# A change to a kernel

A Trainium2 kernel in raw Bass. Each change is traced through the code before it is run; then its result is given, and at the end why.

## The inputs

The reference program's inputs, by name, type and shape:

~~~text
x: float32 [32, 128, 128]
ctx_1024: float32 [32, 128, 128]
L0_xattn_Wq: float32 [128, 128]
L0_xattn_Wk: float32 [128, 128]
L0_xattn_Wv: float32 [128, 128]
L0_xattn_gru_wih: float32 [384, 128]
L0_xattn_gru_whh: float32 [384, 128]
L0_xattn_gru_bih: float32 [384]
L0_xattn_gru_bhh: float32 [384]
L0_xattn_slot_norm_w: float32 [128]
L0_xattn_input_norm_w: float32 [128]
L0_ffn_Wg: float32 [128, 8]
L0_ffn_W1: float32 [8, 128, 512]
L0_ffn_b1: float32 [8, 512]
L0_ffn_W2: float32 [8, 512, 128]
L0_ffn_b2: float32 [8, 128]
~~~

## The kernel

This version passes the check below. Parts that the changes do not touch are left out, as marked.

~~~python
from contextlib import ExitStack
import concourse.bass as bass
from concourse import mybir
F32 = mybir.dt.float32
F32R = mybir.dt.float32r
BF16 = mybir.dt.bfloat16
U32 = mybir.dt.uint32
I32 = mybir.dt.int32
ALU = mybir.AluOpType
ACT = mybir.ActivationFunctionType
AX = mybir.AxisListType
P = 128
def xattn_moe_kernel(nc, x, ctx, proj, gru, columns, Wg, W1, b1, W2, b2, out):
    B, S, D = x.shape
    E, _, F = W1.shape
    TOP = 2
    T = B * S
    CAP = 2 * TOP * T // E
    NTOK = T // P
    GB = 4
    NG = B // GB
    LANES = 4
    ROUNDS = NG // LANES
    ITERS = 3
    GW = GB * S
    FC = F // P
    TILES = TOP * T // P + E - 1
    NJ = TILES + TILES % 2
    SCALE = float(D) ** -0.5
    LOG_P = P.bit_length() - 1
    INVALID = 16384.0
    ln_dram = nc.dram_tensor("ln_rows", [T, D], F32, kind="Internal").ap()
    y_dram = nc.dram_tensor("expert_rows", [TOP * T, D], F32, kind="Internal").ap()
    bias_dram = nc.dram_tensor("bias_parts", [3, E * D], BF16, kind="Internal").ap()
# ... lines 35 to 37 left out
    with ExitStack() as stack:
        def sb(name, shape, dt=F32):
            return stack.enter_context(nc.sbuf_tensor(name, shape, dt))
        def psum(name):
            return stack.enter_context(nc.psum_tensor(name, [P, 512], F32))
        def sem(name):
            return stack.enter_context(nc.semaphore(name))
        def lane_sems(name):
            return [sem(f"{name}{l}") for l in range(LANES)]
# ... lines 47 to 49 left out
        before = sb("before", [P, P], BF16)
        neg_half = sb("neg_half", [P, GB])
        proj_in = sb("proj_in", [P, 3, D])
        gru_in = sb("gru_in", [P, 2, 3, D])
        col_in = sb("col_in", [P, 8])
        wkq = sb("wkq", [P, D])
        wvT = sb("wvT", [P, D])
        gru_hi = sb("gru_hi", [P, 2, 3, D], F32R)
        gru_lo = sb("gru_lo", [P, 2, 3, D], F32R)
        WIH, WHH = 0, 1
        bias_rz = sb("bias_rz", [P, 2])
        bias_hn = sb("bias_hn", [P, 1])
        slot_scale = sb("slot_scale", [P, 1])
# ... lines 63 to 75 left out
        prob = [sb(f"prob{l}", [P, GB, S]) for l in range(LANES)]
        tr = [sb(f"tr{l}", [P, GB, S]) for l in range(LANES)]
        tz = [sb(f"tz{l}", [P, GB, S]) for l in range(LANES)]
        hn = [sb(f"hn{l}", [P, GB, S]) for l in range(LANES)]
        kq = [sb(f"kq{l}", [P, GB, P]) for l in range(LANES)]
        v = [sb(f"v{l}", [P, GB, D + 1]) for l in range(LANES)]
        rms = [sb(f"rms{l}", [P, GB]) for l in range(LANES)]
        peak = [sb(f"peak{l}", [P, GB]) for l in range(LANES)]
        uT, h_hi, h_lo, u_hi, u_lo = (
            [sb(f"{name}{l}", [P, GB, S], dt) for l in range(2)] * 2
            for name, dt in (("uT", F32), ("h_hi", F32R), ("h_lo", F32R), ("u_hi", F32R), ("u_lo", F32R)))
        zsum = [sb(f"zsum{l}", [P, GB]) for l in range(LANES)]
        zinv = [sb(f"zinv{l}", [P, GB]) for l in range(LANES)]
# ... lines 89 to 99 left out
        NP = TOP * NTOK
# ... lines 101 to 105 left out
        restart = sb("restart", [P, E, NTOK])
        at = sb("at", [P, TOP, NTOK])
        mask = sb("mask", [P, TOP, E, NTOK], BF16)
        either = sb("either", [P, E, NTOK], BF16)
# ... lines 110 to 141 left out
        exp2 = sb("exp2", [P, NTOK])
        gate = [sb(f"gate{c}", [P, NTOK]) for c in range(TOP)]
        gsum = sb("gsum", [P, NTOK])
        denom = sb("denom", [P, NTOK])
        RB = 4
        from_col = [sb(f"from_col{b}", [P, 1], U32) for b in range(RB)]
        to_col = [sb(f"to_col{b}", [P, 1], U32) for b in range(RB)]
        rows = [sb(f"rows{b}", [P, D]) for b in range(RB)]
        results = [sb(f"results{b}", [P, D]) for b in range(RB)]
        rowsT = [sb(f"rowsT{b}", [P, P]) for b in range(2)]
        hiddenT = tz[0:2]
        lane_bank = [psum(f"lane_bank{l}") for l in range(LANES)]
        bank_rz, bank_last, bank_hn, bank_xn = (psum(f"bank_{n}") for n in ("rz", "last", "hn", "xn"))
        bank_rows = lane_bank[2:4]
        bank_out = lane_bank[0:2]
        bank_hid = [bank_rz, bank_last]
        s_ident, s_const = sem("ident_set"), sem("const_set")
        s_wload, s_gload, s_wmoe, s_bload = sem("w_loaded"), sem("gru_w_loaded"), sem("moe_w_loaded"), sem("bias_loaded")
        s_wp, s_we = sem("w_product"), sem("w_evacuated")
        s_bcol = sem("bias_columns")
        s_bpart, s_bstore, s_brow, s_bzero = (sem("bias_part"), sem("bias_parts_stored"),
                                             sem("bias_rows_loaded"), sem("bias_rows_zeroed"))
        s_iota, s_iotaf = sem("iotas"), sem("iotas_float")
        s_route, s_mask, s_count = sem("routing_step"), sem("mask"), sem("counts")
        s_hott, s_hot, s_hotv, s_far, s_intile, s_hotrow, s_hotuse, s_table, s_texp = (
            sem(n) for n in ("tile_one_hots", "tile_values", "row_values", "row_distances", "row_in_tile", "row_one_hots", "one_hots_used", "table", "tile_expert"))
        s_shift, s_gexp = sem("logits_shifted"), sem("gate_exps")
        s_gate = sem("gates_step")
# ... lines 170 to 189 left out
        s_pk, s_sub, s_exp, s_zs, s_zi, s_at = (
            sem(n) for n in ("peak", "scores_shifted", "exp", "exp_sum", "exp_inverse", "attn"))
        s_ase, s_ai, s_u, s_un, s_uT, s_uTe = (
            sem(n) for n in ("attn_sum_copied", "attn_inverse", "update_product",
                                   "update_normed", "update_turned", "update_copied"))
        s_R, s_HN, s_Z, s_XN, s_tr, s_hn, s_tz = (
            sem(n) for n in ("r_product", "hn_product", "z_product", "xn_product", "r_tanh", "hn_copied",
                                   "z_tanh"))
        s_hhi, s_hlo, s_ulo = sem("h_high_part"), sem("h_low_part"), sem("update_low_part")
        s_rh, s_npre, s_n, s_hmn, s_zh = (
            sem(n) for n in ("r_times_hn", "n_sum", "n_tanh", "h_minus_n", "z_times"))
# ... lines 201 to 204 left out
        def nth(l, n):
            return LANES * n + l + 1
        def wait_h(eng, l, n):
            if n % ITERS == 0:
                eng.wait_ge(s_h0, nth(l, n // ITERS))
            else:
                eng.wait_ge(s_h, nth(l, n - 1))
        ITER = ["score", "attend", "gates", "update"]
        CYCLE = len(ITER) * ITERS + 1
        LEAD_IN = 3
        SLOTS = LEAD_IN + CYCLE * ROUNDS + LANES
        def slots_of(r):
            start = LEAD_IN + CYCLE * r
            last = r == ROUNDS - 1
            yield "measure", 0, start - (7 if r else 3)
            yield "square", 0, start - 3
            yield "context", 0, start - (3 if r else 2)
            yield "norm", 0, start - 2
            yield "project", 0, start - (2 if r else 1)
            yield "begin", 0, start - (1 if r else 2)
            for i in range(ITERS):
                for k, stage in enumerate(ITER):
                    yield stage, ITERS * r + i, start + len(ITER) * i + k
            yield "finish", 0, start + CYCLE - 1
            yield "weigh", 0, start + CYCLE - 1 + (0 if last else 2)
            yield "route", 0, start + CYCLE - 1 + (1 if last else 7)
            yield "choose", 0, start + CYCLE - 1 + (1 if last else 8)
        plan = {}
        for l in range(LANES):
            for r in range(ROUNDS):
                for stage, n, at_ in slots_of(r):
                    assert (l + at_, stage) not in plan
                    plan[l + at_, stage] = (l, r, n)
        def at_slot(slot):
            return {stage: lrn for (t, stage), lrn in plan.items() if t == slot}
        def num(q, w):
            return q * RB + w
        def turn_of(q, w):
            return q + w // RB
        def wait_pos(eng, s, value):
            if not isinstance(value, int) or value > 0:
                eng.wait_ge(s, value)
        LEAD = 4
        def run_tiles(eng, step):
            last_q = (TILES - 1 - LEAD) // RB
            def plain(j):
                step(j // RB, j % RB, lambda k: 0 <= j + k < TILES)
            for j in range(RB):
                plain(j)
            with eng.Fori(1, last_q) as q:
                for w in range(RB):
                    step(q, w, lambda k: True)
            for j in range(RB * last_q, TILES + 1):
                plain(j)
        def group(t, g):
            return t[:, GB * g:GB * g + GB, :]
        def product_of(l, b):
            at = (D + 1) * (b % 3)
            return (lane_bank[l] if b < 3 else bank_last)[:, at:at + D + 1]
        block = stack.enter_context(nc.Block())
        @block.sync
        def _(sp):
            sp.dma_start(proj_in[:, :, :], proj).then_inc(s_wload, 16)
            sp.dma_start(col_in[:, :], columns).then_inc(s_wload, 16)
            sp.dma_start(group(x2, 0), x_g[0]).then_inc(s_xload[0], 16)
            sp.dma_start(c_in[0][:, :, :], ctx_g[0]).then_inc(s_cload[0], 16)
            sp.dma_start(gru_in[:, :, :, :], gru).then_inc(s_gload, 16)
            for l in range(1, LANES):
                sp.dma_start(group(x2, l), x_g[l]).then_inc(s_xload[l], 16)
                sp.dma_start(c_in[l][:, :, :], ctx_g[l]).then_inc(s_cload[l], 16)
            sp.dma_start(wg_sb[:, :], Wg).then_inc(s_wmoe, 16)
            sp.dma_start(w1_sb[:, :, 0:F], W1.rearrange("e d f -> d e f")).then_inc(s_wmoe, 16)
            sp.dma_start(w1_sb[:, :, F:], b1).then_inc(s_wmoe, 16)
            sp.dma_start(w2_sb[:, :, :, :], W2.rearrange("e (c p) d -> p e c d", p=P)).then_inc(s_wmoe, 16)
            sp.dma_start(b_in[:, :], b2.rearrange("e (q n) -> (e q) n", q=P // E)).then_inc(s_bload, 16)
            sp.wait_ge(s_bpart, 5)
            for k in range(3):
                sp.dma_start(bias_dram[k, :].rearrange("(p n) -> p n", p=P), b_parts[:, k, :]).then_inc(s_bstore, 16)
            sp.wait_ge(s_bstore, 48)
            sp.wait_ge(s_bzero, 1)
            sp.dma_start(b_rows[0:3, :], bias_dram).then_inc(s_brow, 16)
            for slot in range(SLOTS):
                now = at_slot(slot)
                if "route" in now:
                    l, r, _ = now["route"]
                    sp.wait_ge(s_fln, nth(l, r))
                    sp.dma_start(ln_g[LANES * r + l], work[l][:, :, :]).then_inc(s_fst_[l], 16)
                if "begin" in now:
                    l, r, _ = now["begin"]
                    if r + 1 < ROUNDS:
                        g = LANES * (r + 1) + l
                        sp.wait_ge(s_cn, nth(l, r))
                        sp.dma_start(c_in[l][:, :, :], ctx_g[g]).then_inc(s_cload[l], 16)
                        sp.wait_ge(s_xst, nth(l, r))
                        sp.dma_start(group(x2, g), x_g[g]).then_inc(s_xload[l], 16)
            for b in range(RB):
                sp.wait_ge(s_back[b], 16 * len(range(b, TILES, RB)))
            y_c = y_dram.rearrange("(c k b s) d -> c k s b d", c=TOP, b=GB, s=P)
            out_g = out.rearrange("(g b) s d -> g s b d", b=GB)
            def load_results(k):
                if k >= LANES:
                    sp.wait_ge(s_both, k - LANES + 1)
                sp.dma_start(v[k % LANES][:, :, 0:D], y_c[0, k]).then_inc(s_yload[k % LANES], 16)
                sp.dma_start(c_in[k % LANES][:, :, :], y_c[1, k]).then_inc(s_yload[k % LANES], 16)
            for k in range(LANES):
                load_results(k)
            for k in range(NG):
                sp.wait_ge(s_both, k + 1)
                sp.dma_start(out_g[k], group(x2, k)).then_inc(s_out, 16)
                if k + LANES < NG:
                    load_results(k + LANES)
            sp.wait_ge(s_out, 16 * NG)
        @block.tensor
        def _(pe):
            pe.wait_ge(s_wload, 32)
            pe.matmul(bank_rz[:, 0:P], proj_in[:, 0, :], proj_in[:, 1, :], start=True, stop=True).then_inc(s_wp, 1)
            pe.wait_ge(s_ident, 2)
            def turn(bank, src):
                for b in range(GB):
                    last = pe.transpose(bank[:, b * P:(b + 1) * P], src[:, b, :], ident[:, :])
                return last
            def gate_product(bank, side, gate, hi, lo, start, stop):
                pe.matmul(bank[:, :], gru_hi[:, side, gate, :], hi[:, :, :],
                          start=start, stop=False)
                pe.matmul(bank[:, :], gru_lo[:, side, gate, :], hi[:, :, :],
                          start=False, stop=False)
                return pe.matmul(bank[:, :], gru_hi[:, side, gate, :], lo[:, :, :],
                                 start=False, stop=stop)
            def turn_context(l, r):
                pe.wait_ge(s_cn, nth(l, r))
                if r:
                    pe.wait_ge(s_uTe, nth(l, ITERS * r - 1))
                turn(lane_bank[l], work[l]).then_inc(s_cT, 1)
            def turn_x(l, r):
                pe.wait_ge(s_xn_, nth(l, r))
                if r:
                    pe.wait_ge(s_x2, nth(l, r - 1))
                    turn(lane_bank[l], work[l]).then_inc(s_xT, 1)
                else:
                    if l:
                        pe.wait_ge(s_h0, l)
                    turn(bank_hn, uT[l]).then_inc(s_xT, 1)
            def project_kq(l, r, _):
                pe.wait_ge(s_cTe, nth(l, r))
                pe.wait_ge(s_we, 3)
                pe.matmul(lane_bank[l][:, :], wkq[:, :], prob[l][:, :, :], start=True, stop=True)\
                    .then_inc(s_kq, 1)
            for slot in range(SLOTS):
                now = at_slot(slot)
                score, attend, gates = now.get("score"), now.get("attend"), now.get("gates")
                context, project, begin = now.get("context"), now.get("project"), now.get("begin")
                finish, route = now.get("finish"), now.get("route")
                if finish:
                    l, r, _ = finish
                    pe.wait_ge(s_h, nth(l, ITERS * r + ITERS - 1))
                    if r + 1 < ROUNDS:
                        pe.wait_ge(s_ve, nth(l, r + 1))
                    turn(lane_bank[l], hT[l]).then_inc(s_hf, 1)
                if project and not project[1]:
                    project_kq(*project)
                if gates:
                    l, _, n = gates
                    if l or n:
                        pe.wait_ge(s_tz, nth(l, n) - 1)
                    if n == 0:
                        pe.wait_ge(s_we, 6)
                        pe.wait_ge(s_h0, LANES)
                    pe.wait_ge(s_hlo, nth(l, n))
                    gate_product(bank_rz, WHH, 0, h_hi[l], h_lo[l], start=True, stop=False)
                if score:
                    l, _, n = score
                    pe.wait_ge(s_sq, nth(l, n))
                    for b in range(GB):
                        last = pe.matmul(lane_bank[l][:, b:b + 1], work[l][:, b, :], ones_col[:, :],
                                         start=True, stop=True)
                    last.then_inc(s_ssq, 1)
                if begin and not begin[1]:
                    turn_x(*begin[0:2])
                if context and not context[1]:
                    turn_context(*context[0:2])
                if gates:
                    l, _, n = gates
                    pe.wait_ge(s_ulo, nth(l, n))
                    gate_product(bank_rz, WIH, 0, u_hi[l], u_lo[l], start=False, stop=True)\
                        .then_inc(s_R, 1)
                if project and project[1]:
                    project_kq(*project)
                if score:
                    l, _, n = score
                    pe.wait_ge(s_ms, nth(l, n))
                    for b in range(GB):
                        last = pe.matmul(lane_bank[l][:, b * P:(b + 1) * P], hT[l][:, b, :], kq[l][:, b, :],
                                         start=True, stop=True)
                    last.then_inc(s_sc, 1)
                if attend:
                    l, _, n = attend
                    pe.wait_ge(s_at, nth(l, n))
                    if l or n:
                        pe.wait_ge(s_un, nth(l, n) - 1)
                    for b in range(GB):
                        last = pe.matmul(product_of(l, b), prob[l][:, b, :], v[l][:, b, :], start=True, stop=True)
                    last.then_inc(s_u, 1)
                if gates:
                    l, _, n = gates
                    if l or n:
                        pe.wait_ge(s_hn, nth(l, n) - 1)
                    gate_product(bank_hn, WHH, 2, h_hi[l], h_lo[l], start=True, stop=True)\
                        .then_inc(s_HN, 1)
                if route:
                    l, r, _ = route
                    pe.wait_ge(s_fln, nth(l, r))
                    turn(lane_bank[l], work[l]).then_inc(s_fT, 1)
                if context and context[1]:
                    turn_context(*context[0:2])
                if project:
                    l, r, _ = project
                    pe.wait_ge(s_kqe, nth(l, r))
                    for b in range(GB):
                        last = pe.matmul(lane_bank[l][:, b * D:(b + 1) * D], prob[l][:, b, :], wvT[:, :],
                                         start=True, stop=True)
                    last.then_inc(s_v, 1)
                if begin and begin[1]:
                    turn_x(*begin[0:2])
                if score:
                    l, _, n = score
                    pe.wait_ge(s_scs, nth(l, n))
                    turn(lane_bank[l], work[l]).then_inc(s_scT, 1)
                if gates:
                    l, _, n = gates
                    pe.wait_ge(s_tr, nth(l, n))
                    gate_product(bank_rz, WHH, 1, h_hi[l], h_lo[l], start=True, stop=False)
                if attend:
                    l, _, n = attend
                    pe.wait_ge(s_un, nth(l, n))
                    turn(lane_bank[l], work[l]).then_inc(s_uT, 1)
                if gates:
                    l, _, n = gates
                    gate_product(bank_rz, WIH, 1, u_hi[l], u_lo[l], start=False, stop=True)\
                        .then_inc(s_Z, 1)
                if route:
                    l, r, _ = route
                    pe.wait_ge(s_fTe, nth(l, r))
                    pe.wait_ge(s_wmoe, 64)
                    for b in range(GB):
                        last = pe.matmul(lane_bank[l][:, b * E:(b + 1) * E], prob[l][:, b, :], wg_sb[:, :],
                                         start=True, stop=True)
                    last.then_inc(s_lg, 1)
                if gates:
                    l, _, n = gates
                    if l or n:
                        pe.wait_ge(s_npre, nth(l, n) - 1)
                    gate_product(bank_xn, WIH, 2, u_hi[l], u_lo[l], start=True, stop=True)\
                        .then_inc(s_XN, 1)
            pe.wait_ge(s_const, 2)
            pe.wait_ge(s_mask, 3)
            for counted, bank in ((either, bank_hid[0]), (mask[:, 0], bank_xn)):
                pe.matmul(bank[:, 0:E * NTOK], before[:, :], counted[:, :, :], start=True, stop=True)
                pe.matmul(bank[:, E * NTOK:2 * E * NTOK], ones_bf[:, :], counted[:, :, :],
                          start=True, stop=True).then_inc(s_count, 1)
            table = bank_hn[:, 0:2 * NJ]
            pe.wait_ge(s_iotaf, 5)
            pe.matmul(table, zero_bf[:, 0:P], zero_bf[:, :], start=True, stop=False).then_inc(s_hotuse, 2)
            with pe.Fori(0, NP // 16) as q:
                for b in range(2):
# ... lines 469 to 471 left out
                    for i in range(8):
                        last = pe.matmul(table, hot_row[b][:, i, :], hot_value[b][:, i, :],
                                         start=False, stop=False)
                    last.then_inc(s_hotuse, 1)
            pe.matmul(table, zero_bf[:, 0:P], zero_bf[:, :], start=False, stop=True).then_inc(s_table, 1)
            pe.wait_ge(s_brow, 16)
            pe.wait_ge(s_texp, 1)
            def turn_rows(q, w):
                pe.wait_ge(s_rows[w % RB], 16 * (turn_of(q, w) + 1))
                wait_pos(pe, s_xe, num(q, w) - 1)
                pe.transpose(bank_rows[w % 2][:, 0:P], rows[w % RB][:, :], ident[:, :]).then_inc(s_xp, 1)
            def first_layer(q, w):
                pe.wait_ge(s_w1, num(q, w) + 1)
                pe.wait_ge(s_xe, num(q, w) + 1)
                wait_pos(pe, s_ge, num(q, w) - 1)
                for c in range(FC):
                    last = pe.matmul(bank_hid[w % 2][:, c * P:(c + 1) * P], w1_now[w % 2][:, c * P:(c + 1) * P],
                                     rowsT[w % 2][:, :], start=True, stop=True)
                last.then_inc(s_hp, 1)
            def second_layer(q, w):
                e = pe.value_load(tile_expert[0:1, bass.ds(num(q, w), 1)], min_val=0, max_val=E - 1)
                pe.wait_ge(s_ge, num(q, w) + 1)
                wait_pos(pe, s_ye, num(q, w) - 1)
                pe.matmul(bank_out[w % 2][:, 0:D], ones_bf[:, :], b_rows[:, bass.ds(e * D, D)],
                          start=True, stop=False)
                for c in range(FC):
                    last = pe.matmul(bank_out[w % 2][:, 0:D], hiddenT[w % 2][:, c, :],
                                     w2_flat[:, bass.ds(e * F + c * D, D)], start=False, stop=(c == FC - 1))
                last.then_inc(s_yp, 1)
            turn_rows(0, 0)
            turn_rows(0, 1)
            first_layer(0, 0)
            def pe_step(q, w, has):
                if has(1):
                    first_layer(q, w + 1)
                if has(2):
                    turn_rows(q, w + 2)
                if has(0):
                    second_layer(q, w)
            run_tiles(pe, pe_step)
        @block.scalar
        def _(act):
            def copy_context(l, r):
                act.wait_ge(s_cT, nth(l, r))
                act.activation(prob[l][:, :, :], lane_bank[l][:, :], ACT.Copy).then_inc(s_cTe, 1)
            def copy_x(l, r):
                act.wait_ge(s_xT, nth(l, r))
                act.activation(hT[l][:, :, :], (lane_bank[l] if r else bank_hn)[:, :], ACT.Copy).then_inc(s_h0, 1)
            def copy_kq(l, r, _):
                act.wait_ge(s_kq, nth(l, r))
                act.wait_ge(s_bcol, 3)
                act.activation(kq[l][:, :, :], lane_bank[l][:, :], ACT.Copy, scale=slot_scale[:, :])\
                    .then_inc(s_kqe, 1)
            for slot in range(SLOTS):
                now = at_slot(slot)
                score, attend, gates, update = (now.get(k) for k in ITER)
                context, project, begin = now.get("context"), now.get("project"), now.get("begin")
                square, route = now.get("square"), now.get("route")
                if score:
                    l, r, n = score
                    wait_h(act, l, n)
                    if r and n == ITERS * r + 2:
                        act.wait_ge(s_fst_[l], 16 * r)
                    act.activation(work[l][:, :, :], hT[l][:, :, :], ACT.Square).then_inc(s_sq, 1)
                if attend:
                    l, _, n = attend
                    wait_h(act, l, n)
                    if nth(l, n) > 2:
                        act.wait_ge(s_Z, nth(l, n) - 2)
                    act.activation(h_hi[l][:, :, :], hT[l][:, :, :], ACT.Copy).then_inc(s_hhi, 1)
                if square:
                    l, r, _ = square
                    act.wait_ge(s_cload[l], 16 * (r + 1))
                    for b in range(GB):
                        last = act.activation(prob[l][:, b, :], c_in[l][:, b, :], ACT.Square,
                                              accum_out=csum[l][:, b:b + 1])
                    last.then_inc(s_csq, 1)
                if project and not project[1]:
                    copy_kq(*project)
                if begin and not begin[1]:
                    copy_x(*begin[0:2])
                if context and not context[1]:
                    copy_context(*context[0:2])
                if update:
                    l, _, n = update
                    act.wait_ge(s_npre, nth(l, n))
                    act.activation(tr[l][:, :, :], tr[l][:, :, :], ACT.Tanh, bias=col_in[:, 2:3])\
                        .then_inc(s_n, 1)
                if project and project[1]:
                    copy_kq(*project)
                if gates:
                    l, _, n = gates
                    act.wait_ge(s_R, nth(l, n))
                    if n == 0:
                        act.wait_ge(s_bcol, 3)
                    act.activation(tr[l][:, :, :], bank_rz[:, :], ACT.Tanh, bias=bias_rz[:, 0:1], scale=0.5)\
                        .then_inc(s_tr, 1)
                    act.wait_ge(s_HN, nth(l, n))
                    act.activation(hn[l][:, :, :], bank_hn[:, :], ACT.Identity, bias=bias_hn[:, :])\
                        .then_inc(s_hn, 1)
                if context and context[1]:
                    copy_context(*context[0:2])
                if begin and begin[1]:
                    copy_x(*begin[0:2])
                if project:
                    l, r, _ = project
                    act.wait_ge(s_v, nth(l, r))
                    act.activation(v[l][:, :, 0:D], lane_bank[l][:, :].rearrange("p (b d) -> p b d", b=GB), ACT.Copy)\
                        .then_inc(s_ve, 1)
                if route:
                    l, r, _ = route
                    act.wait_ge(s_fT, nth(l, r))
                    act.activation(prob[l][:, :, :], lane_bank[l][:, :], ACT.Copy).then_inc(s_fTe, 1)
                if attend:
                    l, _, n = attend
                    act.wait_ge(s_uT, nth(l, n))
                    act.activation(uT[l][:, :, :], lane_bank[l][:, :], ACT.Copy)
                    if nth(l, n) > 2:
                        act.wait_ge(s_XN, nth(l, n) - 2)
                    act.activation(u_hi[l][:, :, :], lane_bank[l][:, :], ACT.Copy)\
                        .then_inc(s_uTe, 1)
                if score:
                    l, _, n = score
                    act.wait_ge(s_sub, nth(l, n))
                    act.activation(prob[l][:, :, :], prob[l][:, :, :], ACT.Exp).then_inc(s_exp, 1)
                if gates:
                    l, _, n = gates
                    act.wait_ge(s_Z, nth(l, n))
                    act.activation(tz[l][:, :, :], bank_rz[:, :], ACT.Tanh, bias=bias_rz[:, 1:2], scale=0.5)\
                        .then_inc(s_tz, 1)
            act.wait_ge(s_shift, 2)
            act.activation(exps[:, :, :], exps[:, :, :], ACT.Exp).then_inc(s_gexp, 1)
            act.activation(exp2[:, :], exp2[:, :], ACT.Exp).then_inc(s_gexp, 1)
            for k in range(NP // 8):
                act.wait_ge(s_hott, k + 1)
                act.wait_ge(s_hotuse, k + 1)
                act.activation(hot_value[k % 2][:, :, NJ:2 * NJ], hot_tile[k % 2][:, :, :], ACT.Copy,
                               scale=row_f[:, :]).then_inc(s_hotv, 1)
            def copy_rows(q, w):
                act.wait_ge(s_xp, num(q, w) + 1)
                wait_pos(act, s_hp, num(q, w) - 1)
                act.activation(rowsT[w % 2][:, :], bank_rows[w % 2][:, 0:P], ACT.Copy).then_inc(s_xe, 1)
            def gelu(q, w):
                act.wait_ge(s_hp, num(q, w) + 1)
                wait_pos(act, s_yp, num(q, w) - 1)
                for c in range(FC):
                    last = act.activation(hiddenT[w % 2][:, c, :], bank_hid[w % 2][:, c * P:(c + 1) * P], ACT.Gelu,
                                          bias=w1_now[w % 2][:, F + c:F + c + 1])
                last.then_inc(s_ge, 1)
            copy_rows(0, 0)
            copy_rows(0, 1)
            def act_step(q, w, has):
                if has(0):
                    gelu(q, w)
                if has(2):
                    copy_rows(q, w + 2)
            run_tiles(act, act_step)
        @block.vector
        def _(dve):
            def spread(column):
                return column[:, :].unsqueeze(2).to_broadcast([P, GB, P])
            def bank3(bank):
                return bank[:, :].rearrange("p (b s) -> p b s", b=GB)
            def first3(l):
                return lane_bank[l][:, 0:3 * (D + 1)].rearrange("p (b d) -> p b d", b=3)
            dve.wait_ge(s_wload, 32)
            dve.tensor_tensor(bias_rz[:, :], col_in[:, 0:2], col_in[:, 3:5], ALU.add).then_inc(s_we, 1)
            dve.wait_ge(s_we, 1)
            dve.tensor_scalar(bias_rz[:, :], bias_rz[:, :], 0.5, None, ALU.mult).then_inc(s_bcol, 1)
            dve.tensor_scalar(bias_hn[:, :], col_in[:, 5:6], 0.5, None, ALU.mult).then_inc(s_bcol, 1)
            dve.tensor_scalar(slot_scale[:, :], col_in[:, 6:7], SCALE, None, ALU.mult).then_inc(s_bcol, 1)
            dve.tensor_scalar(wvT[:, :], proj_in[:, 2, :], col_in[:, 7:8], None, ALU.mult).then_inc(s_we, 1)
            dve.wait_ge(s_wp, 1)
            dve.tensor_scalar(wkq[:, :], bank_rz[:, 0:P], col_in[:, 7:8], None, ALU.mult).then_inc(s_we, 1)
            dve.wait_ge(s_gload, 16)
            dve.tensor_scalar(gru_in[:, WHH, 2, :], gru_in[:, WHH, 2, :], 0.5, None, ALU.mult).then_inc(s_we, 1)
            dve.wait_ge(s_we, 4)
            dve.tensor_copy(gru_hi[:, :, :, :], gru_in[:, :, :, :]).then_inc(s_we, 1)
            dve.wait_ge(s_we, 5)
            dve.tensor_tensor(gru_lo[:, :, :, :], gru_in[:, :, :, :], gru_hi[:, :, :, :].bitcast(F32),
                              ALU.subtract).then_inc(s_we, 1)
            def bias_parts():
                dve.wait_ge(s_bload, 16)
                dve.tensor_copy(b_parts[:, 0, :], b_in[:, :]).then_inc(s_bpart, 1)
                dve.wait_ge(s_bpart, 1)
                dve.tensor_tensor(b_rest[:, 0, :], b_in[:, :], b_parts[:, 0, :], ALU.subtract).then_inc(s_bpart, 1)
                dve.wait_ge(s_bpart, 2)
                dve.tensor_copy(b_parts[:, 1, :], b_rest[:, 0, :]).then_inc(s_bpart, 1)
                dve.wait_ge(s_bpart, 3)
                dve.tensor_tensor(b_rest[:, 1, :], b_rest[:, 0, :], b_parts[:, 1, :], ALU.subtract)\
                    .then_inc(s_bpart, 1)
                dve.wait_ge(s_bpart, 4)
                dve.tensor_copy(b_parts[:, 2, :], b_rest[:, 1, :]).then_inc(s_bpart, 1)
            def moments_of(g, l, times, st, mo, ve):
                for b in range(GB):
                    last = dve.bn_stats(stats[l][:, b, :], x2[:, GB * g + b, :])
                last.then_inc(st, 1)
                dve.wait_ge(st, times)
                for b in range(GB):
                    last = dve.bn_aggr(moments[l][:, b, :], stats[l][:, b, :])
                last.then_inc(mo, 1)
                dve.wait_ge(mo, times)
                dve.tensor_scalar(rstd[l][:, :], moments[l][:, :, 1], 1e-5, None, ALU.add).then_inc(ve, 1)
            def normed(g, l, to, done):
                for b in range(GB):
                    last = dve.tensor_scalar(to[:, b, :], x2[:, GB * g + b, :], moments[l][:, b, 0:1],
                                             rstd[l][:, b:b + 1], ALU.subtract, ALU.mult)
                last.then_inc(done, 1)
            def norm_x2(l, r, _):
                dve.wait_ge(s_frs, nth(l, r))
                dve.wait_ge(s_uT, nth(l, ITERS * (r + 1) + (-1 if r + 1 == ROUNDS else 1)))
                normed(LANES * r + l, l, work[l], s_fln)
            def mean_square(l, r, _):
                dve.wait_ge(s_csq, nth(l, r))
                dve.tensor_scalar(crms[l][:, :], csum[l][:, :], 1.0 / D, 1e-6, ALU.mult, ALU.add)\
                    .then_inc(s_cms, 1)
            def measure_x(l, r, _):
                dve.wait_ge(s_xload[l], 16 * (r + 1))
                moments_of(LANES * r + l, l, nth(l, r), s_xst, s_xmo, s_xve)
            def norm_x(l, r, _):
                dve.wait_ge(s_xrs, nth(l, r))
                if r:
                    dve.wait_ge(s_cT, nth(l, r))
                elif l >= 2:
                    dve.wait_ge(s_xT, l - 1)
                normed(LANES * r + l, l, work[l] if r else uT[l], s_xn_)
            def choose_experts(l, r, _):
                g = LANES * r + l
                dve.wait_ge(s_lg, nth(l, r))
                dve.tensor_copy(group(logits, g),
                                lane_bank[l][:, 0:GB * E].rearrange("p (b e) -> p b e", b=GB))\
                    .then_inc(s_lge, 1)
                dve.wait_ge(s_lge, nth(l, r))
# ... lines 705 to 711 left out
                last.then_inc(s_topi, 1)
            for slot in range(SLOTS):
                now = at_slot(slot)
                score, attend, update = now.get("score"), now.get("attend"), now.get("update")
                measure, square, context = now.get("measure"), now.get("square"), now.get("context")
                norm, finish, weigh = now.get("norm"), now.get("finish"), now.get("weigh")
                route, choose = now.get("route"), now.get("choose")
                if slot == 6:
                    bias_parts()
                if square and square[1]:
                    mean_square(*square)
                if attend:
                    l, _, n = attend
                    dve.wait_ge(s_exp, nth(l, n))
                    dve.tensor_reduce(zsum[l][:, :], prob[l][:, :, :], AX.X, ALU.add).then_inc(s_zs, 1)
                    dve.wait_ge(s_zs, nth(l, n))
                    dve.reciprocal(zinv[l][:, :], zsum[l][:, :]).then_inc(s_zi, 1)
                if finish:
                    l, r, _ = finish
                    xg = group(x2, LANES * r + l)
                    dve.wait_ge(s_hf, nth(l, r))
                    dve.tensor_tensor(xg, bank3(lane_bank[l]), xg, ALU.add).then_inc(s_x2, 1)
                if update:
                    l, _, n = update
                    dve.wait_ge(s_tr, nth(l, n))
                    dve.wait_ge(s_hn, nth(l, n))
                    dve.scalar_tensor_tensor(tr[l][:, :, :], tr[l][:, :, :], 1.0, hn[l][:, :, :],
                                             ALU.add, ALU.mult).then_inc(s_rh, 1)
                if score:
                    l, _, n = score
                    dve.wait_ge(s_ssq, nth(l, n))
                    dve.tensor_scalar(rms[l][:, :], lane_bank[l][:, 0:GB], 1.0 / D, 1e-6, ALU.mult, ALU.add)\
                        .then_inc(s_ms, 1)
                if update:
# ... lines 746 to 775 left out
                if attend:
# ... lines 777 to 786 left out
                    dve.tensor_scalar(work[l][:, 3, :], product_of(l, 3)[:, 0:D], ainv[l][:, 3:4], None, ALU.mult)\
                        .then_inc(s_un, 1)
                if score:
                    l, _, n = score
                    dve.wait_ge(s_scT, nth(l, n))
                    dve.tensor_reduce(peak[l][:, :], bank3(lane_bank[l]), AX.X, ALU.max).then_inc(s_pk, 1)
                    dve.wait_ge(s_pk, nth(l, n))
                    dve.tensor_tensor(prob[l][:, :, :], bank3(lane_bank[l]), spread(peak[l]), ALU.subtract)\
                        .then_inc(s_sub, 1)
                if update:
                    l, _, n = update
                    dve.wait_ge(s_hmn, nth(l, n))
                    dve.wait_ge(s_tz, nth(l, n))
                    dve.scalar_tensor_tensor(hn[l][:, :, :], tz[l][:, :, :], 1.0, hn[l][:, :, :],
                                             ALU.add, ALU.mult).then_inc(s_zh, 1)
                    dve.wait_ge(s_zh, nth(l, n))
                    dve.scalar_tensor_tensor(hT[l][:, :, :], hn[l][:, :, :], 0.5, tr[l][:, :, :],
                                             ALU.mult, ALU.add).then_inc(s_h, 1)
                if norm and norm[1]:
                    norm_x(*norm)
# ... lines 807 to 809 left out
            def link(ins):
                steps[0] += 1
                ins.then_inc(s_route, 1)
                dve.wait_ge(s_route, steps[0])
            def per_token(t):
                return t.unsqueeze(1).to_broadcast([P, E, NTOK])
            def per_expert(t):
                return t.unsqueeze(2).to_broadcast([P, E, NTOK])
# ... lines 818 to 829 left out
            def places(to, running, bank):
                in_tile_count = bank[:, 0:E * NTOK].rearrange("p (e t) -> p e t", e=E)
                total = bank[:, E * NTOK:2 * E * NTOK]
                link(dve.tensor_tensor_scan(running.rearrange("p e t -> p (e t)"),
                                            restart[:, :, :].rearrange("p e t -> p (e t)"), total, 0.0,
                                            ALU.mult, ALU.add))
                link(dve.tensor_tensor(to, running, total.rearrange("p (e t) -> p e t", e=E), ALU.subtract))
                link(dve.tensor_tensor(to, to, in_tile_count, ALU.add))
            def pick(to, of):
                link(dve.tensor_tensor(picked[:, :, :, :], of, mask[:, :, :, :], ALU.mult))
                link(dve.tensor_reduce(to, picked[:, :, :, :].rearrange("p c e t -> p c t e"), AX.X, ALU.add))
# ... lines 841 to 856 left out
            with dve.Fori(0, NP // 16) as q:
                for b in range(2):
# ... lines 859 to 867 left out
                    dve.tensor_tensor(hot_value[b][:, :, 0:NJ], hot_tile[b][:, :, :],
                                      iota_b[:, bass.ds(16 * q + 8 * b + 1, 8)].unsqueeze(2)
                                      .to_broadcast([P, 8, NJ]), ALU.mult).then_inc(s_hot, 1)
            dve.tensor_tensor(ended[:, :, :], tile_end[0:1, :].unsqueeze(1).to_broadcast([1, NJ, E]),
                              iota_f[0:1, 0:NJ].unsqueeze(2).to_broadcast([1, NJ, E]), ALU.is_le)\
# ... lines 873 to 887 left out
            def from_column(q, w):
                if not (isinstance(q, int) and turn_of(q, w) == 0):
                    dve.wait_ge(s_rows[w % RB], 16 * turn_of(q, w))
                dve.tensor_copy(from_col[w % RB][:, :], from_rows[:, bass.ds(num(q, w), 1)]).then_inc(s_fcol, 1)
            def to_column(q, w):
                if not (isinstance(q, int) and turn_of(q, w) == 0):
                    dve.wait_ge(s_back[w % RB], 16 * turn_of(q, w))
                dve.tensor_copy(to_col[w % RB][:, :], to_rows[:, bass.ds(num(q, w), 1)]).then_inc(s_tcol, 1)
            def copy_w1(q, w):
                e = dve.value_load(tile_expert[0:1, bass.ds(num(q, w), 1)], min_val=0, max_val=E - 1)
                wait_pos(dve, s_ge, num(q, w) - 1)
                wait_pos(dve, s_hp, num(q, w) - 1)
                dve.tensor_copy(w1_now[w % 2][:, :], w1_flat[:, bass.ds(e * (F + FC), F + FC)]).then_inc(s_w1, 1)
            def copy_results(q, w):
                dve.wait_ge(s_yp, num(q, w) + 1)
                dve.tensor_copy(results[w % RB][:, :], bank_out[w % 2][:, 0:D]).then_inc(s_ye, 1)
# ... lines 904 to 916 left out
            def glink(ins):
                gsteps[0] += 1
                ins.then_inc(s_gate, 1)
                dve.wait_ge(s_gate, gsteps[0])
# ... lines 921 to 928 left out
            def dve_step(q, w, has):
                if has(LEAD):
                    from_column(q, w + LEAD)
                if has(2):
                    copy_w1(q, w + 2)
                if has(0):
                    to_column(q, w)
                    copy_results(q, w)
            run_tiles(dve, dve_step)
            for k in range(NG):
                dve.wait_ge(s_yload[k % LANES], 32 * (k // LANES + 1))
                for c, y in enumerate((v[k % LANES], c_in[k % LANES])):
                    if c:
                        dve.wait_ge(s_first, k + 1)
                    for b in range(GB):
                        t = GB * k + b
                        last = dve.scalar_tensor_tensor(x2[:, t, :], y[:, b, 0:D], gate[c][:, t:t + 1], x2[:, t, :],
                                                        ALU.mult, ALU.add)
                    last.then_inc(s_both if c else s_first, 1)
        @block.gpsimd
        def _(pool):
# ... lines 950 to 971 left out
            def inverse_root(column, ready, done, times):
                pool.wait_ge(ready, times)
                pool.tensor_tensor(column[:, :], column[:, :], neg_half[:, :], ALU.pow).then_inc(done, 1)
            for slot in range(SLOTS):
# ... lines 976 to 999 left out
                if "attend" in now:
# ... lines 1001 to 1005 left out
                    pool.tensor_tensor(u_lo[l][:, :, :], uT[l][:, :, :], u_hi[l][:, :, :].bitcast(F32),
                                       ALU.subtract).then_inc(s_ulo, 1)
                if "weigh" in now:
                    l, r, _ = now["weigh"]
# ... lines 1010 to 1020 left out
            def gather(q, w):
                pool.wait_ge(s_fcol, num(q, w) + 1)
                wait_pos(pool, s_xp, num(q, w) - RB + 1)
                pool.sem_inc(s_go, 1)
                pool.indirect_dma_start(rows[w % RB][:, :], None, ln_dram,
                                        bass.IndirectOffsetOnAxis(ap=from_col[w % RB][:, 0:1], axis=0))\
                    .then_inc(s_rows[w % RB], 16)
            def scatter(q, w):
                pool.wait_ge(s_tcol, num(q, w) + 1)
                pool.wait_ge(s_ye, num(q, w) + 1)
                pool.sem_inc(s_go, 1)
                pool.indirect_dma_start(y_dram, bass.IndirectOffsetOnAxis(ap=to_col[w % RB][:, 0:1], axis=0),
                                        results[w % RB][:, :], None, bounds_check=TOP * T - 1, oob_is_err=False)\
                    .then_inc(s_back[w % RB], 16)
            for j in range(LEAD):
                gather(0, j)
            def pool_step(q, w, has):
                if has(LEAD):
                    gather(q, w + LEAD)
                if has(0):
                    scatter(q, w)
            run_tiles(pool, pool_step)
def kernel(**inputs):
# ... lines 1044 to 1050 left out
    D = w["Wq"].shape[0]
    def turned(m):
        return m.reshape(3, D, D).transpose(2, 0, 1)
# ... lines 1054 to 1061 left out
    for name, a in laid_out.items():
        a = _np.ascontiguousarray(a)
        arrays[f"in_{name}"] = a
        args.append(nc.dram_tensor(f"in_{name}", a.shape, _mybir.dt.from_np(a.dtype), kind="ExternalInput").ap())
    out = nc.dram_tensor("out_0", tuple(inputs["x"].shape), F32, kind="ExternalOutput").ap()
# ... lines 1067 to 1070 left out
~~~

## The check

Each version is built for the chip and then run in the instruction-level simulator with its race detector on. The run must end, and the outputs must be finite and agree with the reference within bounds. A version can fail by a data race, a semaphore race, a deadlock, NaN or inf, wrong values, a read of memory that it has not written, or a refusal by the build. The simulator fills memory that was never written with NaN and refuses most reads of bytes that still belong to an earlier tile. The race detector takes semaphore waits and drains, with what follows from them, as order. Queue order serves between TensorE's matmuls and transposes, except in the row-tile case below; on another engine it does not order a compute instruction's write after an earlier compute instruction's read, whatever the distance. It also counts as data races, when nothing orders them, two engines on one PSUM bank and 32-partition quadrant, reads included; two matmuls from different row tiles of one tiling mode into one bank and quadrant; and two Pool instructions in which different Q7 cores both read or both write the same 16 partitions, the cores being counted from each operand's start partition. A wait on an engine's compute instruction covers its earlier compute instructions. Most reads of SBUF or PSUM bytes last written under another tensor's name are refused, padding included.

## Change 1, to the kernel above

~~~diff
--- before.py
+++ after.py
@@ -151,10 +151,10 @@
         rowsT = [sb(f"rowsT{b}", [P, P]) for b in range(2)]
         hiddenT = tz[0:2]
         lane_bank = [psum(f"lane_bank{l}") for l in range(LANES)]
-        bank_rz, bank_last, bank_hn, bank_xn = (psum(f"bank_{n}") for n in ("rz", "last", "hn", "xn"))
+        bank_r, bank_z, bank_hn, bank_xn = (psum(f"bank_{n}") for n in ("r", "z", "hn", "xn"))
         bank_rows = lane_bank[2:4]
         bank_out = lane_bank[0:2]
-        bank_hid = [bank_rz, bank_last]
+        bank_hid = [bank_r, bank_z]
         s_ident, s_const = sem("ident_set"), sem("const_set")
         s_wload, s_gload, s_wmoe, s_bload = sem("w_loaded"), sem("gru_w_loaded"), sem("moe_w_loaded"), sem("bias_loaded")
         s_wp, s_we = sem("w_product"), sem("w_evacuated")
@@ -235,6 +235,8 @@
                 for stage, n, at_ in slots_of(r):
                     assert (l + at_, stage) not in plan
                     plan[l + at_, stage] = (l, r, n)
+        def so_far(stage, slot):
+            return sum(t <= slot and name == stage for t, name in plan)
         def at_slot(slot):
             return {stage: lrn for (t, stage), lrn in plan.items() if t == slot}
         def num(q, w):
@@ -260,7 +262,7 @@
             return t[:, GB * g:GB * g + GB, :]
         def product_of(l, b):
             at = (D + 1) * (b % 3)
-            return (lane_bank[l] if b < 3 else bank_last)[:, at:at + D + 1]
+            return (lane_bank[l] if b < 3 else bank_z)[:, at:at + D + 1]
         block = stack.enter_context(nc.Block())
         @block.sync
         def _(sp):
@@ -317,7 +319,7 @@
         @block.tensor
         def _(pe):
             pe.wait_ge(s_wload, 32)
-            pe.matmul(bank_rz[:, 0:P], proj_in[:, 0, :], proj_in[:, 1, :], start=True, stop=True).then_inc(s_wp, 1)
+            pe.matmul(bank_r[:, 0:P], proj_in[:, 0, :], proj_in[:, 1, :], start=True, stop=True).then_inc(s_wp, 1)
             pe.wait_ge(s_ident, 2)
             def turn(bank, src):
                 for b in range(GB):
@@ -365,12 +367,12 @@
                 if gates:
                     l, _, n = gates
                     if l or n:
-                        pe.wait_ge(s_tz, nth(l, n) - 1)
+                        pe.wait_ge(s_tr, nth(l, n) - 1)
                     if n == 0:
                         pe.wait_ge(s_we, 6)
                         pe.wait_ge(s_h0, LANES)
                     pe.wait_ge(s_hlo, nth(l, n))
-                    gate_product(bank_rz, WHH, 0, h_hi[l], h_lo[l], start=True, stop=False)
+                    gate_product(bank_r, WHH, 0, h_hi[l], h_lo[l], start=True, stop=False)
                 if score:
                     l, _, n = score
                     pe.wait_ge(s_sq, nth(l, n))
@@ -382,11 +384,6 @@
                     turn_x(*begin[0:2])
                 if context and not context[1]:
                     turn_context(*context[0:2])
-                if gates:
-                    l, _, n = gates
-                    pe.wait_ge(s_ulo, nth(l, n))
-                    gate_product(bank_rz, WIH, 0, u_hi[l], u_lo[l], start=False, stop=True)\
-                        .then_inc(s_R, 1)
                 if project and project[1]:
                     project_kq(*project)
                 if score:
@@ -399,11 +396,16 @@
                 if attend:
                     l, _, n = attend
                     pe.wait_ge(s_at, nth(l, n))
-                    if l or n:
-                        pe.wait_ge(s_un, nth(l, n) - 1)
+                    if so_far("gates", slot - 1):
+                        pe.wait_ge(s_tz, so_far("gates", slot - 1))
                     for b in range(GB):
                         last = pe.matmul(product_of(l, b), prob[l][:, b, :], v[l][:, b, :], start=True, stop=True)
                     last.then_inc(s_u, 1)
+                if gates:
+                    l, _, n = gates
+                    pe.wait_ge(s_ulo, nth(l, n))
+                    gate_product(bank_r, WIH, 0, u_hi[l], u_lo[l], start=False, stop=True)\
+                        .then_inc(s_R, 1)
                 if gates:
                     l, _, n = gates
                     if l or n:
@@ -429,17 +431,17 @@
                     l, _, n = score
                     pe.wait_ge(s_scs, nth(l, n))
                     turn(lane_bank[l], work[l]).then_inc(s_scT, 1)
-                if gates:
-                    l, _, n = gates
-                    pe.wait_ge(s_tr, nth(l, n))
-                    gate_product(bank_rz, WHH, 1, h_hi[l], h_lo[l], start=True, stop=False)
                 if attend:
                     l, _, n = attend
                     pe.wait_ge(s_un, nth(l, n))
                     turn(lane_bank[l], work[l]).then_inc(s_uT, 1)
                 if gates:
                     l, _, n = gates
-                    gate_product(bank_rz, WIH, 1, u_hi[l], u_lo[l], start=False, stop=True)\
+                    pe.wait_ge(s_un, so_far("attend", slot))
+                    if l or n:
+                        pe.wait_ge(s_tz, nth(l, n) - 1)
+                    gate_product(bank_z, WHH, 1, h_hi[l], h_lo[l], start=True, stop=False)
+                    gate_product(bank_z, WIH, 1, u_hi[l], u_lo[l], start=False, stop=True)\
                         .then_inc(s_Z, 1)
                 if route:
                     l, r, _ = route
@@ -525,6 +527,7 @@
             for slot in range(SLOTS):
                 now = at_slot(slot)
                 score, attend, gates, update = (now.get(k) for k in ITER)
+                gates_before = at_slot(slot - 1).get("gates")
                 context, project, begin = now.get("context"), now.get("project"), now.get("begin")
                 square, route = now.get("square"), now.get("route")
                 if score:
@@ -533,6 +536,11 @@
                     if r and n == ITERS * r + 2:
                         act.wait_ge(s_fst_[l], 16 * r)
                     act.activation(work[l][:, :, :], hT[l][:, :, :], ACT.Square).then_inc(s_sq, 1)
+                if gates_before:
+                    l, _, n = gates_before
+                    act.wait_ge(s_Z, nth(l, n))
+                    act.activation(tz[l][:, :, :], bank_z[:, :], ACT.Tanh, bias=bias_rz[:, 1:2], scale=0.5)\
+                        .then_inc(s_tz, 1)
                 if attend:
                     l, _, n = attend
                     wait_h(act, l, n)
@@ -564,7 +572,7 @@
                     act.wait_ge(s_R, nth(l, n))
                     if n == 0:
                         act.wait_ge(s_bcol, 3)
-                    act.activation(tr[l][:, :, :], bank_rz[:, :], ACT.Tanh, bias=bias_rz[:, 0:1], scale=0.5)\
+                    act.activation(tr[l][:, :, :], bank_r[:, :], ACT.Tanh, bias=bias_rz[:, 0:1], scale=0.5)\
                         .then_inc(s_tr, 1)
                     act.wait_ge(s_HN, nth(l, n))
                     act.activation(hn[l][:, :, :], bank_hn[:, :], ACT.Identity, bias=bias_hn[:, :])\
@@ -594,11 +602,6 @@
                     l, _, n = score
                     act.wait_ge(s_sub, nth(l, n))
                     act.activation(prob[l][:, :, :], prob[l][:, :, :], ACT.Exp).then_inc(s_exp, 1)
-                if gates:
-                    l, _, n = gates
-                    act.wait_ge(s_Z, nth(l, n))
-                    act.activation(tz[l][:, :, :], bank_rz[:, :], ACT.Tanh, bias=bias_rz[:, 1:2], scale=0.5)\
-                        .then_inc(s_tz, 1)
             act.wait_ge(s_shift, 2)
             act.activation(exps[:, :, :], exps[:, :, :], ACT.Exp).then_inc(s_gexp, 1)
             act.activation(exp2[:, :], exp2[:, :], ACT.Exp).then_inc(s_gexp, 1)
@@ -642,7 +645,7 @@
             dve.tensor_scalar(slot_scale[:, :], col_in[:, 6:7], SCALE, None, ALU.mult).then_inc(s_bcol, 1)
             dve.tensor_scalar(wvT[:, :], proj_in[:, 2, :], col_in[:, 7:8], None, ALU.mult).then_inc(s_we, 1)
             dve.wait_ge(s_wp, 1)
-            dve.tensor_scalar(wkq[:, :], bank_rz[:, 0:P], col_in[:, 7:8], None, ALU.mult).then_inc(s_we, 1)
+            dve.tensor_scalar(wkq[:, :], bank_r[:, 0:P], col_in[:, 7:8], None, ALU.mult).then_inc(s_we, 1)
             dve.wait_ge(s_gload, 16)
             dve.tensor_scalar(gru_in[:, WHH, 2, :], gru_in[:, WHH, 2, :], 0.5, None, ALU.mult).then_inc(s_we, 1)
             dve.wait_ge(s_we, 4)
~~~

### Trace

1. Hunks in order.
   - Names: `bank_rz`, `bank_last` become `bank_r`, `bank_z`; `bank_hid` follows. There are still eight banks.
   - `so_far(stage, slot)`: a Python count over `plan`.
   - `product_of`: product b=3 goes to `bank_z`.
   - PE: the wkq product goes to `bank_r`.
   - PE gates, first block: waits s_tr instead of s_tz, writes `bank_r`.
   - PE: the WIH r product (s_ulo, s_R) moves behind the attend products.
   - PE attend: the s_un wait becomes s_tz >= so_far("gates", slot-1).
   - PE: the WHH z product loses its s_tr wait and moves behind the update turn, into `bank_z`, with waits on s_un and s_tz.
   - ACT: the z tanh moves from the end of slot t to slot t+1, after the Square; the r tanh reads `bank_r`.
   - DVE: wkq is read from `bank_r`.

2. Timetable. Lane l, iteration i of round 0: score at slot 3+4i+l, attend 4+4i+l, gates 5+4i+l, update 6+4i+l. Attends fill slots 4 to 15, gates 5 to 16. Round 1 starts at 16, so its attends begin at 17 and gates at 18. Slot 16 has gates without attend; slot 17 has attend without gates. nth(l,n)=4n+l+1 rises in slot order, so so_far counts match semaphore values: so_far("gates",4)=0, (5)=1, (16)=12, (17)=12; so_far("attend",5)=2, (16)=12.

3. `bank_z`, attend write after z read. Slot 6 attend (l=2) waits s_tz >= 1, the tanh of slot 5's gates. The tanh reads `bank_z` and increments s_tz, so PE overwrites only after that read. Slot 17 waits 12, covering slot 16's gates. At slots 4 and 5 no wait is issued, and no z product has been written yet.

4. `bank_z`, attend write after the previous attend's DVE read. The deleted wait was `pe.wait_ge(s_un, nth(l, n) - 1)`. In slot 5, attend nth=2 overwrites product 3 of attend 1. Does anything hold it? In slot 4 PE already passed `pe.wait_ge(s_un, nth(l, n))` before the update turn, with value 1. The instruction that reads `product_of(l, 3)` carries that increment. PE's program order therefore supplies the removed wait in every slot.

5. `bank_z`, z product after DVE's read in the same slot. Slot 5: gates (0,0) waits s_un >= 2, so attend 2's product 3 has been read. Slot 16: s_un >= 12. It also waits s_tz >= nth-1, the preceding tanh. The WHH and WIH products then stand together, start=True on the first, so no other first-matmul clear falls inside the group. The Trainium skill's PSUM page says a second `first_mm` in a bank clears the first group's bits; none intervenes.

6. `bank_z`, ACT against DVE, which would be a bank conflict even for reads. The tanh of gates t waits s_Z, which follows the s_un wait of slot t. DVE's next read of the bank follows s_u of the next attend slot, and PE issued those products after s_tz. The two readers alternate.

7. `bank_r`. The group opens early in slot t and closes after the attend products, with writes between only to lane banks, `bank_z` or `bank_hn`. Opening waits s_tr >= nth-1, the r tanh that read the bank. The first opening, slot 5, follows s_we >= 6, covering DVE's wkq read (increment 3). Its reader waits s_R. The group spans other banks' starts, which the per-bank zero region leaves alone.

8. Deadlock: ACT's new position. In slot t, ACT does Square, then the tanh waiting s_Z of slot t-1. Square waits s_h of the update in slot t-1, whose DVE step needs s_tz of gates t-2, produced by ACT in slot t-1. That is backward only. PE's slot t-1 z product needs s_un, s_ulo, s_scs, s_kqe and earlier tanhs; the printed ACT producers are in slot t-1 or before. PE attend in slot t needs s_tz of t-1, ahead of everything ACT does in slot t except Square. Square's own s_sq precedes it. The loop does not close on itself.

9. Deadlock: the later R. ACT's r tanh in slot t now waits for a PE step behind s_at and s_tz. DVE's sum for s_at needs s_exp from ACT slot t-1; s_tz comes before the r tanh on ACT. DVE's printed update waits on s_tr, s_hn and s_tz name gates of slot t-1. The pool lines for s_at are left out; s_at already preceded HN, for which ACT waits right after the r tanh. The Square's `s_fst_` wait, first met at slot 24+l, needs norm_x2, which waits only for attend 21+l.

10. h_hi and h_lo reuse. Attend nth at slot t overwrites the buffer of nth-2, whose gates ran in slot t-1. ACT waits s_Z >= nth-2; z is issued after R and HN, so one wait covers all readers. For example, attend 3 at slot 6 waits s_Z >= 1 from slot 5. No cycle arises, because that product never needs slot 6.

11. u_hi, u_lo, uT. u_hi waits s_XN >= nth-2, issued after R and Z. uT is rewritten after s_uT, and PE waited s_ulo of nth-1 earlier in the same slot; that wait still sits before the turn after its move. At slot 17 the s_ulo >= 12 wait was in slot 16. This closes too.

12. Old cover from ACT's end-of-slot s_Z wait. The next slot's unguarded ACT write is the context Square into prob[l], at slot 13+l for round 1. Its last PE reader is attend slot 12+l; ACT passed s_uT of that slot when copying uT, and s_uT follows s_u. Covered. tz[l] is rewritten after s_Z, which follows s_hlo and hence the s_h after DVE's read. DVE's zh waits s_tz for its own nth, so a later tanh is still seen.

13. Ends. The last gates stand at slot 3+13·ROUNDS, and SLOTS-1 is 6+13·ROUNDS, so its tanh is issued. At slot 0, `at_slot(-1)` is empty. Later uses of `bank_hid` come after s_mask, which DVE reaches only past its last update; that update waited s_tz and s_tr. bias_rz for z follows s_bcol >= 3 at slot 5. Operands keep their shapes and engines.

14. Weighing. Left-out pool and DVE lines could hold other waits on these semaphores; the printed lines show none broken. The riskiest new access is attend's product 3 sharing `bank_z` with the z gate. It is closed by `pe.wait_ge(s_tz, so_far("gates", slot - 1))` on one side and `pe.wait_ge(s_un, so_far("attend", slot))` on the other. The forecast is a pass.

Verdict before the run: it passes the check (chance of passing: 89 in 100).

### Result

The version passed the check.

## Why change 1 passed

A near version failed with a data race:

~~~text
PsumBankConflict: PSUM bank conflict (core 0): PE WRITE(bank_z) and the earlier Activation READ(bank_z) both use PSUM bank 5, partitions 0-31, and nothing orders them: the earlier instruction is Activation instruction #279 and engine PE is only synchronized with Activation instructions through #278.
Prior Instruction I-3139 : ACT Activation wait:S[z_product]>=23 out=[dt.float32@tz2_set:[[512, 128], [1, 512]]] in=[dt.float32@bank_z_set:[[512, 128], [1, 512]], dt.float32@bias_rz_set+1:[[2, 128], [1, 1]], 0.5, 0] func=ActivationFunctionType.Tanh  update:S[z_tanh]++1
[cut]
~~~

From that version to this one (the hunks that bear on the fault; 5 others are left out):

~~~diff
--- before.py
+++ after.py
@@ -439,4 +439,6 @@
                     l, _, n = gates
                     pe.wait_ge(s_un, so_far("attend", slot))
+                    if l or n:
+                        pe.wait_ge(s_tz, nth(l, n) - 1)
                     gate_product(bank_z, WHH, 1, h_hi[l], h_lo[l], start=True, stop=False)
                     gate_product(bank_z, WIH, 1, u_hi[l], u_lo[l], start=False, stop=True)\
~~~

The tightest place is the z product, a PE write to `bank_z` after ScalarE's tanh has read that bank. In most slots attend's `pe.wait_ge(s_tz, so_far("gates", slot - 1))` already orders them. Slot 16 and the last gates slot have gates but no attend, so that wait is absent.

In slot 16 lane 2's project wait, `pe.wait_ge(s_kqe, nth(l, r))`, also covers the tanh, because `copy_kq` follows it on ScalarE. In the last gates slot only the added `pe.wait_ge(s_tz, nth(l, n) - 1)`, before `gate_product(bank_z, WHH, 1, ...)`, orders the write. The near version lacked it. Its message names the tanh with `wait:S[z_product]>=23`, instruction #279, and a PE write with PE synchronized only through #278. The PE instruction is cut; likely it is product 24 in slot 29, taking two rounds. If the near version's other PE lines are as printed here, gates 24 then had `s_hlo`, `s_un`, `s_ulo`, `s_tr` and `s_hn` waits, none covering tanh 23.

In the kernel before the change, r and z shared `bank_rz`, and the `s_tz` wait opening each gates block protected it. Splitting the banks turned that wait into one on `s_tr`, so z needed its own.

The rule, two engines on one bank and quadrant unordered, comes from the message. The Trainium skill's PSUM page says such a collision raises an error and can corrupt data on the chip. Dropping only this wait from the passing version is not run.

The trace in hindsight. The forecast was right. Step 5 decided it: "It also waits s_tz >= nth-1, the preceding tanh." It did not say that this wait is the sole guard in the last gates slot, though step 2 had found gates without attend at slot 16; step 14 credits attend's wait instead. Step 9 is false in "waits only for attend 21+l": `norm_x2` also waits `s_frs`. Step 10 is false at the round boundary in "whose gates ran in slot t-1": attend 13 is in slot 17 and gates 11 in slot 15; attend 14 is in slot 18 and gates 12 in slot 16. The `s_Z` wait still covers both. Step 8 is too wide in "Square waits s_h of the update in slot t-1": the first Square of a lane's round waits `s_h0`. Steps 8 and 9 leaned on left-out lines behind `s_at` and `s_scs`; the pass settles their deadlock doubt in the simulator.

To carry over. When a PSUM bank shared by two gate products is split and one product's wait moves to the other reader's semaphore, check that each new bank's first write waits for its own last reader, also in slots where the stage holding another such wait is absent.
